# A change to a kernel

A Trainium2 kernel in raw Bass. Each change is traced through the code before it is run; then its result is given, and at the end why.

## The inputs

From the reference program:

~~~python
kernel_name = 'mk_seq_preln_d1_jaxref_r8_a04b74'
_drawn_inputs = setup_inputs
def setup_inputs(seed: int=0):
    np.random.seed(seed)
    _w = jnp.asarray
    def _L0_attn_setup():
        import jax, jax.numpy as jnp
        import numpy as np
        D_MODEL = 512
        N_HEADS = 32
        HEAD_DIM = D_MODEL // N_HEADS
        CLIP_QKV = 8.0
        ALIBI_BIAS_MAX = 8.0
        LN_EPS = 1e-05
        def _alibi_slopes(n_heads: int, bias_max: float) -> jnp.ndarray:
            next_pow2 = 2 ** int(np.ceil(np.log2(n_heads)))
            m = np.arange(1, next_pow2 + 1, dtype=np.float32) * (bias_max / next_pow2)
            slopes = 1.0 / np.power(2.0, m)
            if next_pow2 != n_heads:
                slopes = np.concatenate([slopes[1::2], slopes[::2]])[:n_heads]
            return jnp.asarray(slopes)
        def _layer_norm(x, w, b):
            mu = jnp.mean(x, axis=-1, keepdims=True)
            var = jnp.mean(jnp.square(x - mu), axis=-1, keepdims=True)
            return (x - mu) * jax.lax.rsqrt(var + LN_EPS) * w + b
        key = jax.random.key(seed)
        ks = jax.random.split(key, 3)
        B, S = (1, 256)
        hidden_states = jax.random.normal(ks[0], (B, S, D_MODEL), dtype=jnp.float32)
        Wqkv = jax.random.normal(ks[1], (3 * D_MODEL, D_MODEL), dtype=jnp.float32) * 0.02
        Wout = jax.random.normal(ks[2], (D_MODEL, D_MODEL), dtype=jnp.float32) * 0.02
        return {'hidden_states': hidden_states, 'Wqkv': Wqkv, 'q_ln_w': jnp.ones((D_MODEL,), jnp.float32), 'q_ln_b': jnp.zeros((D_MODEL,), jnp.float32), 'k_ln_w': jnp.ones((D_MODEL,), jnp.float32), 'k_ln_b': jnp.zeros((D_MODEL,), jnp.float32), 'Wout': Wout}
    _L0_attn_in = _L0_attn_setup()
    def _L0_ffn_setup():
        import jax, jax.numpy as jnp
        import numpy as np
        K, OUT, IN = (4, 512, 512)
        key = jax.random.key(seed)
        k1, k2, k3 = jax.random.split(key, 3)
        x = jax.random.normal(k1, (4, 256, IN), dtype=jnp.float32)
        bits = jax.random.randint(k2, (K, OUT, IN), 0, 2)
        bases = (2 * bits - 1).astype(jnp.int8)
        alphas = jax.random.uniform(k3, (K, OUT, 1), dtype=jnp.float32)
        return {'x': x, 'bases': bases, 'alphas': alphas}
    _L0_ffn_in = _L0_ffn_setup()
    _d = {'L0_attn_hidden_states': _L0_attn_in['hidden_states'], 'L0_attn_Wqkv': _L0_attn_in['Wqkv'], 'L0_attn_q_ln_w': _L0_attn_in['q_ln_w'], 'L0_attn_q_ln_b': _L0_attn_in['q_ln_b'], 'L0_attn_k_ln_w': _L0_attn_in['k_ln_w'], 'L0_attn_k_ln_b': _L0_attn_in['k_ln_b'], 'L0_attn_Wout': _L0_attn_in['Wout'], 'L0_ffn_bases': _L0_ffn_in['bases'], 'L0_ffn_alphas': _L0_ffn_in['alphas']}
    _x0 = _d['L0_attn_hidden_states']
    _d['L0_attn_hidden_states'] = jax.random.normal(jax.random.fold_in(jax.random.key(seed), 1), (2, 1024, 512), dtype=_x0.dtype)
    del _x0
    return _d
def setup_inputs(seed=0):
    import zlib
    import numpy as np
    out = dict(_drawn_inputs(seed))
    spreads = {'L0_attn_q_ln_w': (1.0, 0.6),
     'L0_attn_q_ln_b': (0.0, 0.8),
     'L0_attn_k_ln_w': (1.0, 0.6),
     'L0_attn_k_ln_b': (0.0, 0.8)}
    factors = {}
    for name, (base, spread) in spreads.items():
        noise = np.random.default_rng([zlib.crc32(name.encode()), seed]).standard_normal(out[name].shape)
        drawn = base * np.exp(spread * noise) if base else spread * noise
        out[name] = jnp.asarray(drawn.astype(out[name].dtype))
    for name, factor in factors.items():
        out[name] = (out[name] * factor).astype(out[name].dtype)
    return out
~~~

## The kernel

This version passes the check below. Parts that the changes do not touch are left out, as marked.

~~~python
from contextlib import ExitStack
import numpy as np
import concourse.bass as bass
from concourse import mybir
F32 = mybir.dt.float32
F32R = mybir.dt.float32r
BF16 = mybir.dt.bfloat16
ALU = mybir.AluOpType
ACT = mybir.ActivationFunctionType
AX = mybir.AxisListType
ds = bass.ds
P = 128
BANK = 512
D = 512
DC = D // P
BATCH, SEQ = 2, 1024
TILES = BATCH * SEQ // P
TPB = SEQ // P
HEADS, HD = 32, 16
G = 4
GROUPS = BATCH * HEADS // G
GPB = HEADS // G
VW = 32
CLIP = 8.0
EPS = 1e-5
# ... lines 26 to 41 stand in the diff
STACKS = 3
def unit_columns(u):
    half, kb = UNITS[u]
    first = max(kb * P, half * BANK)
    return first, (half + 1) * BANK - first
def is_diagonal(u):
    half, kb = UNITS[u]
    return kb * P >= half * BANK
# ... lines 50 to 59 left out
ENTRIES = exp_entries()
NE = len(ENTRIES)
assert all(ENTRIES[k][1][0] % PAIR == k % PAIR for k in range(NE))
UNIT_END = [max(k for k in range(NE) if ENTRIES[k][0] == u) for u in range(NU)]
EXP_RING = 3
EARLY = 14
# ... lines 66 to 71 left out
def entry_place(s):
    n, k = s // NE, s % NE
    return 1 + CYCLE * n + k + (k >= TURN_AT)
# ... lines 75 to 78 left out
    for hp in range(PAIR):
# ... lines 80 to 89 left out
PIECES = max_pieces()
NM = len(PIECES)
MAX_RING = 4
STATS = 3
def piece_plan():
    plan, at = [], [0] * PAIR
    for v in range(NE):
        half = (v + 1) % PAIR
        rest = unit_columns(ENTRIES[(v - EARLY) % NE][0])[1] == P and ENTRIES[(v - EARLY) % NE][0] // (NU // 2) == v % PAIR
        if rest or at[half] == NM:
            plan.append([])
        else:
            plan.append([(at[half], half)])
            at[half] += 1
    assert at == [NM] * PAIR
    return plan
PLAN = piece_plan()
TAKES = [take for step in PLAN for take in step]
TAKE_PLACE = {take: k for k, take in enumerate(TAKES)}
NTAKE = len(TAKES)
# ... lines 110 to 122 stand in the diff
            return stack.enter_context(nc.sbuf_tensor(name, shape, dt))
# ... lines 124 to 130 stand in the diff
    with ctx:
# ... lines 132 to 140 stand in the diff
        wout_hi = sb("wout_hi", [P, DC, D], F32R)
        wout_lo = sb("wout_lo", [P, DC, D], F32R)
        wffn_hi = sb("wffn_hi", [P, DC, D], F32R)
        wffn_lo = sb("wffn_lo", [P, DC, D], F32R)
# ... lines 145 to 157 stand in the diff
            qk_bias = sb("qk_bias", [P, 2, D])
            x_in = [sb(f"x_in{i}", [P, D]) for i in range(2)]
            xn = [sb(f"xn{i}", [P, D]) for i in range(2)]
            xt_hi = [sb(f"xt_hi{i}", [P, DC, P], F32R) for i in range(2)]
# ... lines 162 to 168 stand in the diff
            x_rs = [sb(f"x_rs{i}", [P, 1]) for i in range(2)]
            qk_stat = sb("qk_stat", [P, 2, 6])
# ... lines 171 to 173 left out
        sb = alloc(ctx)
        probs = [sb(f"probs{i}", [P, G, BANK]) for i in range(P_SLOTS)]
# ... lines 176 to 183 stand in the diff
            bases_sb = sb("bases_sb", [P, 4, DC, D], BF16)
            alpha_sb = sb("alpha_sb", [P, 4, D])
            wffn_sum = sb("wffn_sum", [P, DC, D])
        sb = alloc(ctx)
        o_in = [sb(f"o_in{i}", [P, DC, P]) for i in range(2)]
        inv_in = [sb(f"inv_in{i}", [P, P]) for i in range(2)]
        sums = sb("sums", [P, BATCH, HEADS * SEQ // P])
        inv = sb("inv", [P, BATCH, HEADS * SEQ // P])
# ... lines 192 to 203 left out
        ps = ctx.enter_context(nc.psum_tensor("ps", [P, 8, BANK], F32))
        XT_BANK, QK_BANK, V_BANK, QKT_BANK = 0, (1, 3), 5, 6
        EXP_BANK, PV_BANK, MAX_BANK = 4, 7, 0
        O_BANK, YT_BANK, FF_BANK = (0, 1), (2, 3), (4, 5)
        ident_zero, ident_ready, masks_loaded, stats_cleared = (
            sem("ident_zero"), sem("ident_ready"), sem("masks_loaded"), sem("stats_cleared"))
        eps_ready, ones_ready = sem("eps_ready"), sem("ones_ready")
        wqkv_loaded = [sem(f"w{n}_loaded") for n in "qkv"]
        gain_loaded, wout_loaded, bases_loaded, alphas_loaded = (
            sem("gain_loaded"), sem("wout_loaded"), sem("bases_loaded"), sem("alphas_loaded"))
        wqkv_hi_ready, wqkv_ready = sem("wqkv_hi_ready"), sem("wqkv_ready")
        wout_hi_ready, wout_ready = sem("wout_hi_ready"), sem("wout_ready")
        wffn_term_ready, wffn_summed = sem("wffn_term_ready"), sem("wffn_summed")
        wffn_hi_ready, wffn_ready = sem("wffn_hi_ready"), sem("wffn_ready")
        waits_passed = [sem("waits_passed_dve"), sem("waits_passed_pool")]
        x_loaded = [sem(f"x_loaded{i}") for i in range(2)]
        x_stats, x_var, x_dev, x_inv, x_normed = (
            sem("x_stats"), sem("x_var"), sem("x_dev"), sem("x_inv"), sem("x_normed"))
        xt_done, xt_hi_ready, xt_ready = sem("xt_done"), sem("xt_hi_ready"), sem("xt_ready")
        qk_done, v_done = sem("qk_done"), sem("v_done")
        qk_clipped, v_clipped = sem("qk_clipped"), sem("v_clipped")
# ... lines 225 to 231 stand in the diff
        v_loaded = [sem(f"v_loaded{i}") for i in range(2)]
        shift_loaded = [sem(f"shift_loaded{i}") for i in range(2)]
        max_scored, max_taken, max_joined, max_turned = (
            sem("max_scored"), sem("max_taken"), sem("max_joined"), sem("max_turned"))
        shift_hi_ready, shift_ready = sem("shift_hi_ready"), sem("shift_ready")
        scored, exp_done, masked, pv_done, o_ready = (
            sem("scored"), sem("exp_done"), sem("masked"), sem("pv_done"), sem("o_ready"))
        o_stored = [sem(f"o_stored{i}") for i in range(2)]
        o_loaded = [sem(f"o_loaded{i}") for i in range(2)]
        xr_loaded = [sem(f"xr_loaded{i}") for i in range(4)]
        sums_loaded, inverted, inv_stored = sem("sums_loaded"), sem("inverted"), sem("inv_stored")
        att_ready, att_hi_ready, att_lo_ready = (
            sem("att_ready"), sem("att_hi_ready"), sem("att_lo_ready"))
        proj_done, x2_ready = sem("proj_done"), sem("x2_ready")
        y_stats, y_var, y_dev, y_inv, y_normed = (
            sem("y_stats"), sem("y_var"), sem("y_dev"), sem("y_inv"), sem("y_normed"))
        yt_done, yt_hi_ready, yt_ready = sem("yt_done"), sem("yt_hi_ready"), sem("yt_ready")
        ff_done, y_ready = sem("ff_done"), sem("y_ready")
        y_stored = [sem(f"y_stored{i}") for i in range(2)]
        block = ctx.enter_context(nc.Block())
# ... lines 252 to 254 left out
        def wait_apart(eng, semaphore, value):
            eng.wait_ge(semaphore, value)
            eng.sem_inc(waits_passed[eng is nc.gpsimd], 1)
        def run_tiles(eng, step, first, last):
            run(eng, step, first, last)
        def run_steps(eng, step, first=FIRST_STEP):
            run(eng, step, first, LAST_STEP)
        def ring_free(eng, place):
            place -= EXP_RING
            if place < 0:
                return
            n, k = (place - 1) // CYCLE, (place - 1) % CYCLE
            if (place == 0 or k == TURN_AT) and n + 1 < GROUPS:
                eng.wait_ge(shift_hi_ready, 2 * (n + 2))
            else:
                eng.wait_ge(exp_done, NE * n + min(k + 1, NE) if k < TURN_AT else NE * n + k)
# ... lines 271 to 275 left out
        def _(sp):
# ... lines 277 to 283 left out
            sp.dma_start(mask_sb[:], masks).then_inc(masks_loaded, 16)
            for i in range(2):
                sp.dma_start(qk_gain[:, i, :], qk_w[i:i + 1, :].partition_broadcast(P)).then_inc(gain_loaded, 16)
                sp.dma_start(qk_bias[:, i, :], qk_b[i:i + 1, :].partition_broadcast(P)).then_inc(gain_loaded, 16)
            def tile_step(s):
                t = s + 3
                if 2 <= t < TILES:
                    sp.wait_ge(x_normed, t - 1)
                    sp.dma_start(x_in[t % 2][:], x[t]).then_inc(x_loaded[t % 2], 16)
                t = s
                if 0 <= t < TILES:
                    sp.wait_ge(v_clipped, t + 1)
                    sp.dma_start(v_dram[t // TPB, :, t % TPB, :, :].rearrange("g p n -> p g n"),
                                 v_ext[t % 2][:].rearrange("p (g h) n -> p g (h n)", g=GPB)
                                 ).then_inc(v_stored[t % 2], 16)
# ... lines 299 to 325 stand in the diff
                        sp.wait_ge(pv_done, NU * (n - 1))
                    sp.dma_start(v_sb[n % 2][:], v_dram.rearrange("b g k p n -> (b g) k p n")[n]
# ... lines 328 to 330 left out
                for n, half in ((s - 1, 1), (s, 0)):
                    if 0 <= n < GROUPS:
# ... lines 333 to 338 stand in the diff
                    store_inverses(0)
                    sp.wait_ge(inv_stored, 16)
# ... lines 341 to 347 left out
            def load_sums_of_tile(t):
                sp.dma_start(o_in[t % 2][:], o_dram[t // TPB, 0:HD, :, ds((t % TPB) * P, P)]
                             .rearrange("(c r) h t -> (r h) c t", c=DC)).then_inc(o_loaded[t % 2], 16)
                rows = inv_dram[t // TPB, :, ds((t % TPB) * P, P)]
                sp.dma_start(inv_in[t % 2][:], rows.rearrange("(a h) t -> a h t", a=1)
                             .broadcast_to([HD // DC, HEADS, P])).then_inc(o_loaded[t % 2], 16)
            def load_residual(t):
                sp.dma_start(x2[t % 4][:], x[t]).then_inc(xr_loaded[t % 4], 16)
            def load_sums(b):
                for half in range(2):
                    sp.wait_ge(o_stored[half], 16 * (GROUPS if b else GROUPS - 1 - half))
# ... lines 359 to 365 left out
            def output_step(s):
# ... lines 367 to 383 left out
                if s == 1:
                    sp.wait_ge(inv_stored, 16 * BATCH)
# ... lines 386 to 389 left out
        def _(pool):
# ... lines 391 to 399 left out
            def low_chunk(lo, whole, hi, hi_ready_, ready, c):
                pool.wait_ge(hi_ready_, c + 1)
# ... lines 402 to 407 stand in the diff
                        pool.wait_ge(gain_loaded, 4 * 16)
                    pool.wait_ge(qk_normed, t + 1)
# ... lines 410 to 448 stand in the diff
                    pool.dma_start(bases_sb[:, k, :, :],
                                   bases_t[k].rearrange("(c p) o -> p c o", p=P)).then_inc(bases_loaded, 16)
# ... lines 451 to 454 left out
            def sum_bases(c):
                for k in range(4):
                    to = wffn_sum[:, c, :] if k == 0 else wffn_term[:, k % 2, :]
                    done = 3 * c + max(k - 1, 0)
                    if done:
                        pool.wait_ge(wffn_summed, done)
                    pool.tensor_tensor(to, bases_sb[:, k, c, :], alpha_sb[:, k, :],
                                       ALU.mult).then_inc(wffn_term_ready, 1)
                    if k:
                        pool.wait_ge(wffn_term_ready, 4 * c + k + 1)
                        if done:
                            pool.wait_ge(wffn_summed, done)
                        pool.tensor_tensor(wffn_sum[:, c, :], wffn_sum[:, c, :], wffn_term[:, k % 2, :],
                                           ALU.add).then_inc(wffn_summed, 1)
            def exp_step(s):
# ... lines 470 to 489 stand in the diff
                    if s == WFFN_AT[c]:
# ... lines 491 to 494 left out
                if 0 <= s < GROUPS * NE:
                    u, heads = ENTRIES[s % NE]
                    weights = probs[(s // NE * NU + u) % P_SLOTS]
                    if is_diagonal(u) and heads[-1] % PAIR + len(heads) - 1:
# ... lines 499 to 508 left out
            def output_step(s):
                t = s + 3
                if 0 <= t < TILES:
# ... lines 512 to 518 left out
                    pool.tensor_tensor(att_lo[t % 2][:], att[t % 2][:], att_hi[t % 2][:].bitcast(F32),
                                       ALU.subtract).then_inc(att_lo_ready, 1)
            run_outputs(pool, output_step)
        @block.scalar
        def _(act):
            def high_weights(i):
                act.wait_ge(wqkv_loaded[i], 16)
                for c in range(DC):
                    mine = slice(i * D, (i + 1) * D)
                    act.activation(wqkv_hi[:, c, mine], wqkv_raw[:, c, mine], ACT.Copy).then_inc(wqkv_hi_ready, 1)
            act.wait_ge(eps_ready, 1)
            def tile_step(s):
                if s == -1:
                    high_weights(0)
                if s == 0:
                    high_weights(1)
                    high_weights(2)
                t = s + 1
                if 0 <= t < TILES:
                    act.wait_ge(xt_done, t + 1)
                    if t >= 2:
                        act.wait_ge(v_done, t - 1)
                    act.activation(xt_hi[t % 2][:].rearrange("p c t -> p (c t)"), ps[:, XT_BANK, :],
                                   ACT.Copy).then_inc(xt_hi_ready, 1)
                t = s - 2
                half = ds((t % 2) * P, P)
# ... lines 545 to 551 stand in the diff
                t = s + 2
# ... lines 553 to 558 stand in the diff
                    act.activation(qk_sd[t % 2][:], qk_mv[t % 2][:, :, 1], ACT.Sqrt, bias=eps[:]).then_inc(qk_dev, 1)
            run_tiles(act, tile_step, -2, TILES + 1)
            def exp_step(s):
                if s == GROUPS * NE:
                    high_attention(0)
                n = (s + NE - TURN_AT) // NE
                if s % NE == TURN_AT % NE and 0 <= n < GROUPS:
                    act.wait_ge(max_turned, n + 1)
                    turned = ps[0:G * TPB, EXP_BANK + turn_place(n) % EXP_RING, 0:P]
                    act.activation(shift[n % 2][:], turned, ACT.Copy, scale=-1.0).then_inc(shift_hi_ready, 1)
                    act.activation(shift_hi[n % 2][:], turned, ACT.Copy, scale=-1.0).then_inc(shift_hi_ready, 1)
                if 0 <= s < GROUPS * NE:
                    u, heads = ENTRIES[s % NE]
                    w = s // NE * NU + u
                    cols = unit_columns(u)[1]
                    act.wait_ge(scored, s + 1)
# ... lines 575 to 584 left out
                if s in WEIGHTS_AT:
# ... lines 586 to 588 left out
                    if c < DC:
                        act.activation(wout_hi[:, c, :], wout_raw[:, c, :], ACT.Copy).then_inc(wout_hi_ready, 1)
# ... lines 591 to 609 left out
            def output_step(s):
# ... lines 611 to 618 left out
                if 0 <= t < TILES:
# ... lines 620 to 622 left out
                    act.activation(yt_hi[t % 2][:].rearrange("p c t -> p (c t)"), ps[:, YT_BANK[t % 2], :],
                                   ACT.Copy).then_inc(yt_hi_ready, 1)
            run_outputs(act, output_step)
        @block.vector
        def _(dve):
            def low_weights(i):
                for c in range(DC):
                    mine = slice(i * D, (i + 1) * D)
                    dve.wait_ge(wqkv_hi_ready, DC * i + c + 1)
                    dve.tensor_tensor(wqkv_lo[:, c, mine], wqkv_raw[:, c, mine], wqkv_hi[:, c, mine].bitcast(F32),
                                      ALU.subtract).then_inc(wqkv_ready, 1)
            def tile_step(s):
# ... lines 635 to 640 left out
                if 0 <= t < TILES:
                    dve.wait_ge(xt_hi_ready, t + 1)
                    dve.tensor_tensor(xt_lo[t % 2][:].rearrange("p c t -> p (c t)"), ps[:, XT_BANK, :],
                                      xt_hi[t % 2][:].bitcast(F32).rearrange("p c t -> p (c t)"),
                                      ALU.subtract).then_inc(xt_ready, 1)
# ... lines 646 to 650 left out
                    dve.bn_aggr(x_mv[t % 2][:], x_stat[:]).then_inc(x_var, 1)
# ... lines 652 to 661 stand in the diff
                    dve.reciprocal(x_rs[t % 2][:], x_sd[t % 2][:]).then_inc(x_inv, 1)
# ... lines 663 to 665 left out
                    dve.tensor_scalar(xn[t % 2][:], x_in[t % 2][:], x_mv[t % 2][:, 0:1], x_rs[t % 2][:],
                                      ALU.subtract, ALU.mult).then_inc(x_normed, 1)
                t = s
                if 0 <= t < TILES:
                    dve.wait_ge(qk_done, t + 1)
                    if t >= 2:
                        dve.wait_ge(qkt_done, t - 1)
                    bank = QK_BANK[t % 2]
# ... lines 674 to 676 left out
                    for i in range(2):
                        dve.bn_stats(qk_stat[:, i, :], qk[t % 2][:, i, :]).then_inc(qk_stats, 1)
# ... lines 679 to 710 left out
            def take_max(n, m, half):
                segments, cols, z, diagonal = PIECES[m]
                bank = MAX_BANK + (NTAKE * n + TAKE_PLACE[m, half]) % MAX_RING
                scores = ps[:, bank, 0:len(segments) * cols]
                hp, i, _ = segments[0]
                mine = stats[n % 2][:, half, :, :, z]
# ... lines 717 to 773 left out
        def _(pe):
            def product(to, hi, lo, w_hi, w_lo):
                for c in range(DC):
                    pe.matmul(to, hi[:, c, :], w_hi[:, c, :], start=(c == 0), stop=False)
                    pe.matmul(to, hi[:, c, :], w_lo[:, c, :], start=False, stop=False)
                    last = pe.matmul(to, lo[:, c, :], w_hi[:, c, :], start=False, stop=(c == DC - 1))
                return last
            def turn(bank, rows):
                for c in range(DC):
                    last = pe.transpose(ps[:, bank, c * P:(c + 1) * P], rows[:, c * P:(c + 1) * P], ident[:])
                return last
            pe.wait_ge(ident_ready, 1)
            def tile_step(s):
                t = s + 1
                if 0 <= t < TILES:
                    pe.wait_ge(x_normed, t + 1)
                    if t >= 1:
                        pe.wait_ge(xt_ready, t)
                    turn(XT_BANK, xn[t % 2]).then_inc(xt_done, 1)
                t = s
                if 0 <= t < TILES:
                    pe.wait_ge(xt_ready, t + 1)
                    if t >= 2:
                        pe.wait_ge(qk_clipped, t - 1)
                    for i in range(2):
                        if t == 0:
                            pe.wait_ge(wqkv_ready, DC * (i + 1))
                        last = product(ps[:, QK_BANK[t % 2] + i, :], xt_hi[t % 2], xt_lo[t % 2],
                                       wqkv_hi[:, :, i * D:(i + 1) * D], wqkv_lo[:, :, i * D:(i + 1) * D])
                    last.then_inc(qk_done, 1)
                    if t == 0:
                        pe.wait_ge(wqkv_ready, DC * 3)
                    if t >= 1:
                        pe.wait_ge(v_clipped, t)
                    product(ps[:, V_BANK, :], xt_hi[t % 2], xt_lo[t % 2],
                            wqkv_hi[:, :, 2 * D:3 * D], wqkv_lo[:, :, 2 * D:3 * D]).then_inc(v_done, 1)
                t = s - 1
# ... lines 811 to 817 stand in the diff
                segments, cols, _, diagonal = PIECES[m]
# ... lines 819 to 825 stand in the diff
                    pe.wait_ge(max_taken, at - MAX_RING + 1)
                if diagonal:
                    mine = slice(half * HALF_ROWS, (half + 1) * HALF_ROWS)
# ... lines 829 to 863 stand in the diff
                first_q, cols = unit_columns(u)
                if u == 0:
                    pe.wait_ge(v_loaded[n % 2], 16 * (n // 2 + 1))
                if kb == 0 and 2 * n + half >= 1:
                    pe.wait_ge(o_ready, 2 * n + half)
                pe.wait_ge(exp_done, entries_to(w))
                if is_diagonal(u):
                    pe.wait_ge(masked, masks_before(w) + 2)
                to = first_q - half * BANK
                last_kb = (half + 1) * TPB // 2 - 1
                for j in range(G):
                    last = pe.matmul(ps[j * VW:(j + 1) * VW, PV_BANK, to:to + cols],
                                     v_sb[n % 2][:, kb, j * VW:(j + 1) * VW],
                                     probs[w % P_SLOTS][:, j, 0:cols],
                                     start=(kb == 0), stop=(kb == last_kb))
                last.then_inc(pv_done, 1)
            def exp_step(s):
# ... lines 881 to 903 stand in the diff
                exp_step(s)
            tile_step(TILES)
            run_steps(pe, exp_step, FIRST_STEP + EARLY_STEPS)
            pe.wait_ge(o_ready, 2 * GROUPS)
# ... lines 908 to 933 left out
def alibi_rows(bf16, order):
    steps = np.arange(1, HEADS + 1, dtype=np.float32) * (ALIBI_MAX / HEADS)
    slopes = (1.0 / np.power(2.0, steps)).astype(np.float32)
    bias = slopes[:, None].astype(np.float64) * np.arange(SEQ) / SCALE
    rows = np.ones((2, BIAS_ROWS + SHIFT_ROWS, HEADS, SEQ), dtype=bf16)
    for n in range(3):
        part = bias.astype(np.float32).astype(bf16)
# ... lines 941 to 956 stand in the diff
    import concourse.bacc as bacc
    from concourse.bass_utils import run_bass_kernel_spmd
    x = np.asarray(L0_attn_hidden_states)
    order = np.arange(HEADS).reshape(G, GPB).T.reshape(-1)
    wqkv = np.asarray(L0_attn_Wqkv).reshape(3, HEADS, HD, D).copy()
    wqkv[2] = wqkv[2, order]
    wout = np.asarray(L0_attn_Wout).reshape(D, HEADS, HD)[:, order]
    arrays = {
        "x": np.ascontiguousarray(x.reshape(TILES, P, D)),
        "wqkv_t": np.ascontiguousarray(wqkv.reshape(3 * D, D).T),
        "qk_w": np.stack([np.asarray(L0_attn_q_ln_w), np.asarray(L0_attn_k_ln_w)]),
        "qk_b": np.stack([np.asarray(L0_attn_q_ln_b), np.asarray(L0_attn_k_ln_b)]),
        "wout_t": np.ascontiguousarray(wout.transpose(2, 1, 0).reshape(D, D)),
# ... lines 970 to 975 stand in the diff
    args = [nc.dram_tensor(f"in_{k}", a.shape, mybir.dt.from_np(a.dtype), kind="ExternalInput").ap()
            for k, a in arrays.items()]
    out = nc.dram_tensor("out", (TILES, P, D), F32, kind="ExternalOutput").ap()
    build(nc, *args, out)
    r = run_bass_kernel_spmd(nc, [{f"in_{k}": a for k, a in arrays.items()}], core_ids=[0])
    return r.results[0]["out"].reshape(x.shape)
~~~

## The check

Each version is built for the chip and then run in the instruction-level simulator with its race detector on. The run must end, and the outputs must be finite and agree with the reference within bounds. A version can fail by a data race, a semaphore race, a deadlock, NaN or inf, wrong values, a read of memory that it has not written, or a refusal by the build. The simulator fills memory that was never written with NaN and refuses most reads of bytes that still belong to an earlier tile.

## Change 1, to the kernel above

~~~diff
--- before.py
+++ after.py
@@ -26,16 +26,16 @@
 SCALE = HD ** -0.5
 ALIBI_MAX = 8.0
 MASKED = -1e30
-TERMS = [(0, 0), (0, 1), (1, 0)]
-NT = len(TERMS)
+TERMS = [(0, 0), (0, 1), (1, 0), (1, 1), (0, 2), (2, 0)]
+NT = 3
 BIAS_ROWS = 6
 SHIFT_ROWS = 2
-MAX_K = NT * HD + BIAS_ROWS
-EXP_K = MAX_K + SHIFT_ROWS
+FIRST_K = NT * HD + BIAS_ROWS
+SECOND_K = NT * HD + SHIFT_ROWS
 PAIR = 2
 HALF_ROWS = P // PAIR
-STEP = P // HALF_ROWS
-assert EXP_K <= HALF_ROWS
+STEP_ROWS = HALF_ROWS - SECOND_K
+STEP = -(-P // (STEP_ROWS + 1))
 UNITS = [(h, kb) for h in range(2) for kb in range((h + 1) * TPB // 2)]
 NU = len(UNITS)
 P_SLOTS = 4
@@ -110,13 +110,14 @@
 FIRST_STEP = -NE - EARLY
 LAST_STEP = GROUPS * NE + PV_AFTER + COPY_AFTER
 EARLY_STEPS = 8
-STACKS_AT = 11
-LOADS = 12
+STACKS_AT = 14
+assert STACKS_AT - 2 >= TPB and STACKS_AT % 4 == 2
+STACK_LOADS = 2 * PAIR * 2 * NT + 2 * PAIR + PAIR
 WFFN_AT = [NE + NE // 3 + 2 * NE * c for c in range(DC)]
 WOUT_AT = [2 * NE + NE // 3 + 2 * NE * c for c in range(DC)]
 WEIGHTS_AT = [NE * 2 // 3 + 5 * c for c in range(DC)] + [(GROUPS - 2) * NE + 6 * c for c in range(DC)]
-MASK_COLS = 4 * P + G * HALF_ROWS
-def build(nc, x, wqkv_t, qk_w, qk_b, wout_t, bases_t, alphas, bias_rows, masks, out):
+MASK_COLS = 2 * P + G * HALF_ROWS
+def build(nc, x, wqkv_t, qk_w, qk_b, wout_t, bases_t, alphas, bias_rows, step_rows, masks, out):
     ctx = ExitStack()
     def alloc(stack):
         def sb(name, shape, dt=F32):
@@ -124,7 +125,7 @@
         return sb
     def sem(name):
         return ctx.enter_context(nc.semaphore(name))
-    parts_dram = nc.dram_tensor("parts_dram", [2, 2, PAIR, BATCH, GPB * HD, PAIR, SEQ], F32).ap()
+    parts_dram = nc.dram_tensor("parts_dram", [2, 3, PAIR, BATCH, GPB * HD, PAIR, SEQ], BF16).ap()
     v_dram = nc.dram_tensor("v_dram", [BATCH, GPB, TPB, P, G * VW], F32).ap()
     o_dram = nc.dram_tensor("o_dram", [BATCH, VW, HEADS, SEQ], F32).ap()
     inv_dram = nc.dram_tensor("inv_dram", [BATCH, HEADS, SEQ], F32).ap()
@@ -132,9 +133,8 @@
         sb = alloc(ctx)
         ident = sb("ident", [P, P])
         mask_sb = sb("mask_sb", [P, MASK_COLS], BF16)
-        step_k, step_q = mask_sb[:, 0:P], mask_sb[:, P:2 * P]
-        late_q = [mask_sb[:, (2 + h) * P:(3 + h) * P] for h in range(2)]
-        one_hot = mask_sb[:, 4 * P:MASK_COLS].rearrange("p (r t) -> p r t", r=G)
+        late_q = [mask_sb[:, h * P:(h + 1) * P] for h in range(2)]
+        one_hot = mask_sb[:, 2 * P:MASK_COLS].rearrange("p (r t) -> p r t", r=G)
         stats = [sb(f"stats{i}", [P, PAIR, PAIR, TPB, STATS]) for i in range(2)]
         peak = [sb(f"peak{i}", [P, G * TPB]) for i in range(2)]
         eps = sb("eps", [P, 1])
@@ -145,13 +145,14 @@
         wffn_term = sb("wffn_term", [P, 2, D])
         with ExitStack() as staging:
             sb = alloc(staging)
-            parts_second = sb("parts1", [P, 2, 2, DC, 2 * P], F32R)
+            parts_second = sb("parts1", [P, 3, 2, DC, 2 * P], BF16)
             wqkv_raw = sb("wqkv_raw", [P, DC, 3 * D])
         sb = alloc(ctx)
-        ring = [[sb(f"stack_{name}{i}", [P, PAIR, SEQ], F32R) for name in "qk"] for i in (2, 0, 1)]
-        stack_q, stack_k = [[ring[(i + 1) % STACKS][side] for i in range(STACKS)] for side in range(2)]
-        with ExitStack() as first:
-            sb = alloc(first)
+        ring = [[sb(f"{part}_{name}{i}", [P, PAIR, SEQ], BF16) for part in ("first", "second") for name in "qk"]
+                for i in (2, 0, 1)]
+        first_q, first_k, second_q, second_k = [[ring[(i + 1) % STACKS][side] for i in range(STACKS)] for side in range(4)]
+        with ExitStack() as projections:
+            sb = alloc(projections)
             wqkv_hi = sb("wqkv_hi", [P, DC, 3 * D], F32R)
             wqkv_lo = sb("wqkv_lo", [P, DC, 3 * D], F32R)
             qk_gain = sb("qk_gain", [P, 2, D])
@@ -162,7 +163,8 @@
             xt_lo = [sb(f"xt_lo{i}", [P, DC, P], F32R) for i in range(2)]
             qk = [sb(f"qk{i}", [P, 2, D]) for i in range(2)]
             v_ext = [sb(f"v_ext{i}", [P, HEADS, VW]) for i in range(2)]
-            parts = [sb("parts0", [P, 2, 2, DC, 2 * P], F32R), parts_second]
+            rest = sb("rest", [P, 2, DC, P])
+            parts = [sb("parts0", [P, 3, 2, DC, 2 * P], BF16), parts_second]
             x_stat = sb("x_stat", [P, 6])
             x_mv = [sb(f"x_mv{i}", [P, 2]) for i in range(2)]
             x_sd = [sb(f"x_sd{i}", [P, 1]) for i in range(2)]
@@ -176,8 +178,8 @@
         v_sb = [sb(f"v_sb{i}", [P, TPB, G * VW]) for i in range(2)]
         o_sb = [sb(f"o_sb{i}", [P, BANK]) for i in range(2)]
         shift = [sb(f"shift{i}", [G * TPB, P]) for i in range(2)]
-        shift_hi = [sb(f"shift_hi{i}", [G * TPB, P], F32R) for i in range(2)]
-        shift_lo = [sb(f"shift_lo{i}", [G * TPB, P], F32R) for i in range(2)]
+        shift_hi = [sb(f"shift_hi{i}", [G * TPB, P], BF16) for i in range(2)]
+        shift_lo = [sb(f"shift_lo{i}", [G * TPB, P], BF16) for i in range(2)]
         with ExitStack() as staging:
             sb = alloc(staging)
             wout_raw = sb("wout_raw", [P, DC, D])
@@ -225,7 +227,8 @@
         qk_stats, qk_var, qk_dev, qk_inv, qk_normed = (
             sem("qk_stats"), sem("qk_var"), sem("qk_dev"), sem("qk_inv"), sem("qk_normed"))
         qk_scaled, qk_ready = sem("qk_scaled"), sem("qk_ready")
-        qkt_done, hi_ready, lo_ready = sem("qkt_done"), sem("hi_ready"), sem("lo_ready")
+        qkt_done, hi_ready, rest_ready, mid_ready, lo_ready = (
+            sem("qkt_done"), sem("hi_ready"), sem("rest_ready"), sem("mid_ready"), sem("lo_ready"))
         v_stored = [sem(f"v_stored{i}") for i in range(2)]
         parts_stored = [sem(f"parts_stored{i}") for i in range(2)]
         stack_loaded = [sem(f"stack_loaded{i}") for i in range(STACKS)]
@@ -299,27 +302,64 @@
                 t = s - 2
                 if 0 <= t < TILES and t % 2:
                     sp.wait_ge(lo_ready, t + 1)
+                    sp.wait_ge(mid_ready, t + 1)
                     tt = t - 1
-                    for n in range(2):
+                    for n in range(3):
                         for i in range(2):
                             for half in range(PAIR):
                                 sp.dma_start(
                                     parts_dram[i, n, half, tt // TPB, :, :, ds((tt % TPB) * P, 2 * P)],
-                                    parts[t // 2 % 2][:, n, i, :, :].bitcast(F32)
+                                    parts[t // 2 % 2][:, n, i, :, :]
                                     .rearrange("p (a e) t -> p e a t", a=PAIR)[:, half]
                                     ).then_inc(parts_stored[t // 2 % 2], 16)
             def projections_over():
                 for i in range(2):
-                    sp.wait_ge(parts_stored[i], 8 * 16 * TILES // 4)
+                    sp.wait_ge(parts_stored[i], 12 * 16 * TILES // 4)
                     sp.wait_ge(v_stored[i], 16 * TILES // 2)
                 sp.wait_ge(qkt_done, TILES)
             def load_last_weights():
                 for k in range(4):
                     sp.dma_start(alpha_sb[:, k, :], alphas[k:k + 1, :].partition_broadcast(P)).then_inc(alphas_loaded, 16)
                 sp.dma_start(wout_raw[:], wout_t.rearrange("(c p) o -> p c o", p=P)).then_inc(wout_loaded, 16)
-            run_tiles(sp, tile_step, -1, TILES + 1)
+            def load_stack(n):
+                loaded = stack_loaded[n % STACKS]
+                b, g = n // GPB, n % GPB
+                if n < STACKS:
+                    for i, dst in ((0, second_q), (1, second_k)):
+                        for half in range(PAIR):
+                            at = half * HALF_ROWS + SECOND_K
+                            sp.dma_start(dst[n][at:at + STEP_ROWS, :, :], step_rows[i]).then_inc(loaded, 16)
+                for i, dst in ((0, first_q), (1, first_k), (0, second_q), (1, second_k)):
+                    second = dst is second_q or dst is second_k
+                    for half in range(PAIR):
+                        at = half * HALF_ROWS
+                        for r in range(NT):
+                            term = TERMS[r + NT * second][i]
+                            sp.dma_start(dst[n % STACKS][at + r * HD:at + (r + 1) * HD, :, :],
+                                         parts_dram[i, term, half, b, g * HD:(g + 1) * HD]).then_inc(loaded, 16)
+                        at += NT * HD
+                        if not second:
+                            sp.dma_start(dst[n % STACKS][at:at + BIAS_ROWS, :, :],
+                                         bias_rows[i, g, half, 0:BIAS_ROWS]).then_inc(loaded, 16)
+                        elif i == 1:
+                            sp.dma_start(dst[n % STACKS][at:at + SHIFT_ROWS, :, :],
+                                         bias_rows[i, g, half, BIAS_ROWS:BIAS_ROWS + SHIFT_ROWS]).then_inc(loaded, 16)
+            def tile_step_and_stacks(s):
+                tile_step(s)
+                if s == STACKS_AT:
+                    for i in range(2):
+                        sp.wait_ge(parts_stored[i], 12 * 16 * (STACKS_AT - 2) // 4)
+                    sp.wait_ge(wqkv_ready, 3 * DC)
+                    for n in range(2):
+                        load_stack(n)
+            run_tiles(sp, tile_step_and_stacks, -1, TILES + 1)
             projections_over()
             def group_step(s):
+                n = s + 2
+                if 2 <= n < GROUPS:
+                    if n >= STACKS:
+                        sp.wait_ge(scored, NE * (n - STACKS + 1))
+                    load_stack(n)
                 n = s + 1
                 if 0 <= n < GROUPS:
                     if n >= 2:
@@ -333,6 +373,15 @@
                         sp.wait_ge(o_ready, 2 * n + half + 1)
                         sp.dma_start(o_dram[n // GPB, :, ds((n % GPB) * G, G), half * BANK:(half + 1) * BANK]
                                      .rearrange("r j t -> j r t"), o_sb[half][:]).then_inc(o_stored[half], 16)
+                n = s + 1
+                if 0 <= n < GROUPS:
+                    sp.wait_ge(shift_ready, n + 1)
+                    for r, part in ((0, shift_hi), (1, shift_lo)):
+                        for half in range(PAIR):
+                            row = half * HALF_ROWS + NT * HD + r
+                            sp.dma_start(second_q[n % STACKS][row:row + 1, :, :].rearrange("p a t -> p (a t)"),
+                                         part[n % 2][half * PAIR * TPB:(half + 1) * PAIR * TPB, :]
+                                         ).then_inc(shift_loaded[n % 2], 16)
                 if s == GROUPS - 2:
                     load_sums(0)
                 if s == GROUPS - 1:
@@ -402,6 +451,13 @@
                 pool.tensor_tensor(lo[:, c, :], whole[:, c, :], hi[:, c, :].bitcast(F32),
                                    ALU.subtract).then_inc(ready, 1)
             def tile_step(s):
+                t = s - 2
+                if 0 <= t < TILES:
+                    pool.wait_ge(mid_ready, t + 1)
+                    half = ds((t % 2) * P, P)
+                    pair = parts[t // 2 % 2]
+                    pool.tensor_tensor(pair[:, 2, :, :, half], rest[:], pair[:, 1, :, :, half],
+                                       ALU.subtract).then_inc(lo_ready, 1)
                 t = s
                 if 0 <= t < TILES:
                     if t == 0:
@@ -410,39 +466,7 @@
                     pool.tensor_tensor(qk[t % 2][:], qk[t % 2][:], qk_gain[:], ALU.mult).then_inc(qk_scaled, 1)
                     pool.wait_ge(qk_scaled, t + 1)
                     pool.tensor_tensor(qk[t % 2][:], qk[t % 2][:], qk_bias[:], ALU.add).then_inc(qk_ready, 1)
-            def load_stack(n, k):
-                i, half, which = k // 6, k // 3 % PAIR, k % 3
-                dst = (stack_q, stack_k)[i][n % STACKS]
-                at = half * HALF_ROWS
-                b, g = n // GPB, n % GPB
-                mine = parts_dram[i, :, half, b, g * HD:(g + 1) * HD]
-                if which == 0:
-                    at += i * 2 * HD
-                    src = mine[0]
-                    rows = HD
-                elif which == 1:
-                    at += (1 - i) * HD
-                    src = mine
-                    rows = 2 * HD
-                else:
-                    at += NT * HD
-                    rows = BIAS_ROWS + (SHIFT_ROWS if i == 1 else 0)
-                    src = bias_rows[i, g, half, 0:rows]
-                pool.dma_start(dst[at:at + rows, :, :], src).then_inc(stack_loaded[n % STACKS], 16)
-            def tile_step_and_stacks(t):
-                tile_step(t)
-                if t == STACKS_AT:
-                    for i in range(2):
-                        pool.wait_ge(parts_stored[i], 8 * 16 * TPB // 4)
-                    pool.wait_ge(wqkv_ready, 3 * DC)
-                if t >= STACKS_AT:
-                    for k in range(LOADS // 2):
-                        at = (t - STACKS_AT) * (LOADS // 2) + k
-                        if at < 2 * LOADS:
-                            load_stack(at // LOADS, at % LOADS)
-            run_tiles(pool, tile_step_and_stacks, 0, TILES - 1)
-            for i in range(2):
-                pool.wait_ge(parts_stored[i], 8 * 16 * TILES // 4)
+            run_tiles(pool, tile_step, 0, TILES + 1)
             def load_bases():
                 pool.wait_ge(v_loaded[0], 16)
                 for k in range(4):
@@ -470,20 +494,8 @@
                 n = (s + NE - TURN_AT) // NE
                 if s % NE == TURN_AT % NE and 0 <= n < GROUPS:
                     pool.wait_ge(shift_hi_ready, 2 * (n + 1))
-                    pool.tensor_tensor(shift_lo[n % 2][:], shift[n % 2][:], shift_hi[n % 2][:].bitcast(F32),
+                    pool.tensor_tensor(shift_lo[n % 2][:], shift[n % 2][:], shift_hi[n % 2][:],
                                        ALU.subtract).then_inc(shift_ready, 1)
-                    pool.wait_ge(shift_ready, n + 1)
-                    for r, part in ((0, shift_hi), (1, shift_lo)):
-                        for half in range(PAIR):
-                            row = half * HALF_ROWS + MAX_K + r
-                            pool.dma_start(stack_q[n % STACKS][row:row + 1, :, :].rearrange("p a t -> p (a t)"),
-                                           part[n % 2][half * PAIR * TPB:(half + 1) * PAIR * TPB, :].bitcast(F32)
-                                           ).then_inc(shift_loaded[n % 2], 16)
-                n, k = s // NE + 2, s % NE
-                if 2 <= n < GROUPS and k < LOADS:
-                    if n >= STACKS and k == 0:
-                        pool.wait_ge(scored, NE * (n - STACKS + 1))
-                    load_stack(n, k)
                 if s == -EARLY:
                     load_bases()
                 for c in range(DC):
@@ -545,7 +557,7 @@
                 if 0 <= t < TILES:
                     act.wait_ge(qkt_done, t + 1)
                     if t >= 4 and t % 2 == 0:
-                        act.wait_ge(parts_stored[t // 2 % 2], 8 * 16 * (t // 4))
+                        act.wait_ge(parts_stored[t // 2 % 2], 12 * 16 * (t // 4))
                     act.activation(parts[t // 2 % 2][:, 0, :, :, half],
                                    ps[:, QKT_BANK:QKT_BANK + 2, :].rearrange("p i (c t) -> p i c t", c=DC),
                                    ACT.Copy).then_inc(hi_ready, 1)
@@ -553,6 +565,10 @@
                 if 0 <= t < TILES:
                     act.wait_ge(x_var, t + 1)
                     act.activation(x_sd[t % 2][:], x_mv[t % 2][:, 1:2], ACT.Sqrt, bias=eps[:]).then_inc(x_dev, 1)
+                t = s - 2
+                if 0 <= t < TILES:
+                    act.wait_ge(rest_ready, t + 1)
+                    act.activation(parts[t // 2 % 2][:, 1, :, :, half], rest[:], ACT.Copy).then_inc(mid_ready, 1)
                 t = s
                 if 0 <= t < TILES:
                     act.wait_ge(qk_var, t + 1)
@@ -652,10 +668,12 @@
                 t = s - 2
                 if 0 <= t < TILES:
                     dve.wait_ge(hi_ready, t + 1)
-                    pair, half = parts[t // 2 % 2], ds((t % 2) * P, P)
-                    dve.tensor_tensor(pair[:, 1, :, :, half],
+                    if t >= 1:
+                        dve.wait_ge(lo_ready, t)
+                    dve.tensor_tensor(rest[:],
                                       ps[:, QKT_BANK:QKT_BANK + 2, :].rearrange("p i (c t) -> p i c t", c=DC),
-                                      pair[:, 0, :, :, half].bitcast(F32), ALU.subtract).then_inc(lo_ready, 1)
+                                      parts[t // 2 % 2][:, 0, :, :, ds((t % 2) * P, P)],
+                                      ALU.subtract).then_inc(rest_ready, 1)
                 t = s + 2
                 if 0 <= t < TILES:
                     dve.wait_ge(x_dev, t + 1)
@@ -811,7 +829,7 @@
                 if 0 <= t < TILES:
                     pe.wait_ge(qk_ready, t + 1)
                     if t >= 1:
-                        pe.wait_ge(lo_ready, t)
+                        pe.wait_ge(rest_ready, t)
                     turn(QKT_BANK, qk[t % 2][:, 0, :])
                     turn(QKT_BANK + 1, qk[t % 2][:, 1, :]).then_inc(qkt_done, 1)
             def score_max(n, m, half):
@@ -819,7 +837,7 @@
                 at = NTAKE * n + TAKE_PLACE[m, half]
                 bank = MAX_BANK + at % MAX_RING
                 if TAKE_PLACE[m, half] == 0:
-                    pe.wait_ge(stack_loaded[n % STACKS], LOADS * 16 * (n // STACKS + 1))
+                    pe.wait_ge(stack_loaded[n % STACKS], 16 * (4 + STACK_LOADS * (n // STACKS + 1)))
                 if at < MAX_RING:
                     pe.wait_ge(qk_clipped, TILES - (at < MAX_RING - 1))
                 else:
@@ -829,35 +847,42 @@
                     for h in range(2):
                         pe.matmul(ps[:, bank, :].rearrange("p (r h t) -> p r h t", r=G, h=2)[:, :, h, :],
                                   late_q[h][mine, :], one_hot[mine, :, :], start=(h == 0), stop=False)
-                rows = slice(half * HALF_ROWS, half * HALF_ROWS + MAX_K)
+                rows = slice(half * HALF_ROWS, half * HALF_ROWS + FIRST_K)
                 for r, (hp, i, key) in enumerate(segments):
                     last = pe.matmul(ps[:, bank, r * cols:(r + 1) * cols],
-                                     stack_q[n % STACKS][rows, hp, i * P:(i + 1) * P],
-                                     stack_k[n % STACKS][rows, hp, key:key + cols],
+                                     first_q[n % STACKS][rows, hp, i * P:(i + 1) * P],
+                                     first_k[n % STACKS][rows, hp, key:key + cols],
                                      start=not diagonal, stop=not diagonal or r == len(segments) - 1)
                 last.then_inc(max_scored, 1)
-            def score(s):
+            def score(s, second):
                 n = s // NE
                 u, heads = ENTRIES[s % NE]
-                first_q, cols = unit_columns(u)
+                at_q, cols = unit_columns(u)
                 kb = UNITS[u][1]
-                place = entry_place(s)
-                bank = EXP_BANK + place % EXP_RING
+                bank = EXP_BANK + entry_place(s) % EXP_RING
                 if s % NE == 0:
                     pe.wait_ge(shift_loaded[n % 2], 64 * (n // 2 + 1))
-                ring_free(pe, place)
-                for r, j in enumerate(heads):
-                    half, hp = j % PAIR, j // PAIR
-                    rows = slice(half * HALF_ROWS, half * HALF_ROWS + EXP_K)
-                    last = pe.matmul(ps[:, bank, r * cols:(r + 1) * cols],
-                                     stack_k[n % STACKS][rows, hp, kb * P:(kb + 1) * P],
-                                     stack_q[n % STACKS][rows, hp, first_q:first_q + cols],
-                                     start=True, stop=not is_diagonal(u))
-                    if is_diagonal(u):
-                        rows = slice(half * HALF_ROWS, (half + 1) * HALF_ROWS)
-                        last = pe.matmul(ps[:, bank, r * cols:r * cols + P], step_k[rows, :], step_q[rows, :],
-                                         start=False, stop=True)
-                last.then_inc(scored, 1)
+                if not second:
+                    ring_free(pe, entry_place(s))
+                def product(stack_k, stack_q, rows, r, start, stop, first, last):
+                    return pe.matmul(ps[:, bank, r * cols + first:r * cols + last],
+                                     stack_k[n % STACKS][rows, heads[r] // PAIR, kb * P:(kb + 1) * P],
+                                     stack_q[n % STACKS][rows, heads[r] // PAIR, at_q + first:at_q + last],
+                                     start=start, stop=stop)
+                at = heads[0] % PAIR * HALF_ROWS
+                first_rows, second_rows = slice(at, at + FIRST_K), slice(at, at + SECOND_K)
+                if not second:
+                    product(first_k, first_q, first_rows, 0, True, False, 0, cols)
+                    return
+                for r in range(len(heads)):
+                    if r > 0:
+                        product(first_k, first_q, first_rows, r, True, False, 0, cols)
+                    past = P if is_diagonal(u) else 0
+                    if past:
+                        done = product(second_k, second_q, slice(at, at + HALF_ROWS), r, False, past == cols, 0, past)
+                    if past < cols:
+                        done = product(second_k, second_q, second_rows, r, False, True, past, cols)
+                done.then_inc(scored, 1)
             def weigh(w):
                 u, n = w % NU, w // NU
                 half, kb = UNITS[u]
@@ -881,23 +906,25 @@
                 n = (s + NE - TURN_AT) // NE
                 if s % NE == TURN_AT % NE and 0 <= n < GROUPS:
                     if n == 0:
-                        pe.wait_ge(lo_ready, TILES)
+                        pe.wait_ge(rest_ready, TILES)
                         pe.wait_ge(v_clipped, TILES)
                     ring_free(pe, turn_place(n))
                     pe.wait_ge(max_joined, n + 1)
                     pe.transpose(ps[0:G * TPB, EXP_BANK + turn_place(n) % EXP_RING, 0:P],
                                  peak[n % 2][:], ident[:]).then_inc(max_turned, 1)
                 if 0 <= s < GROUPS * NE:
-                    score(s)
+                    score(s, False)
+                v, n = (s + EARLY) % NE, (s + EARLY) // NE + 1
+                if 0 <= n < GROUPS:
+                    for m, half in PLAN[v]:
+                        score_max(n, m, half)
+                if 0 <= s < GROUPS * NE:
+                    score(s, True)
                 e = s - PV_AFTER
                 if 0 <= e < GROUPS * NE:
                     u = ENTRIES[e % NE][0]
                     if e % NE == UNIT_END[u]:
                         weigh(e // NE * NU + u)
-                v, n = (s + EARLY) % NE, (s + EARLY) // NE + 1
-                if 0 <= n < GROUPS:
-                    for m, half in PLAN[v]:
-                        score_max(n, m, half)
             run_tiles(pe, tile_step, -1, TILES - 1)
             pe.wait_ge(masks_loaded, 16)
             for s in range(FIRST_STEP, FIRST_STEP + EARLY_STEPS):
@@ -941,16 +968,19 @@
         bias = bias - part.astype(np.float64)
         rows[1, 2 * n] = part
         rows[0, 2 * n + 1] = -part
-    rows = rows[:, :, order].astype(np.float32).reshape(2, BIAS_ROWS + SHIFT_ROWS, GPB, PAIR, PAIR, SEQ)
+    rows = rows[:, :, order].reshape(2, BIAS_ROWS + SHIFT_ROWS, GPB, PAIR, PAIR, SEQ)
     return np.ascontiguousarray(rows.transpose(0, 2, 4, 1, 3, 5))
+def step_rows(bf16):
+    block = np.arange(SEQ) % P // STEP
+    level = np.arange(1, STEP_ROWS + 1)[:, None]
+    rows = np.stack([np.where(level > block, MASKED, 0.0), np.where(level == block, 1.0, 0.0)])
+    return np.ascontiguousarray(np.broadcast_to(rows[:, :, None, :], (2, STEP_ROWS, PAIR, SEQ)).astype(bf16))
 def mask_rows(bf16):
     p = np.arange(HALF_ROWS)[:, None]
     t = np.arange(P)[None, :]
-    step_k = np.where((p + 1 == t // STEP) & (p + 1 < HALF_ROWS), 1.0, 0.0)
-    step_q = np.where(p + 1 > t // STEP, MASKED, 0.0)
     late = [np.where(t < p + h * HALF_ROWS, MASKED, 0.0) for h in range(2)]
     one_hot = np.tile(np.eye(HALF_ROWS), (1, G))
-    return np.tile(np.concatenate([step_k, step_q] + late + [one_hot], axis=1), (PAIR, 1)).astype(bf16)
+    return np.tile(np.concatenate(late + [one_hot], axis=1), (PAIR, 1)).astype(bf16)
 def kernel(L0_attn_hidden_states, L0_attn_Wqkv, L0_attn_q_ln_w, L0_attn_q_ln_b, L0_attn_k_ln_w,
            L0_attn_k_ln_b, L0_attn_Wout, L0_ffn_bases, L0_ffn_alphas):
     import ml_dtypes
@@ -970,6 +1000,7 @@
         "bases_t": np.ascontiguousarray(np.asarray(L0_ffn_bases).transpose(0, 2, 1)),
         "alphas": np.ascontiguousarray(np.asarray(L0_ffn_alphas)[:, :, 0]),
         "bias_rows": alibi_rows(ml_dtypes.bfloat16, order),
+        "step_rows": step_rows(ml_dtypes.bfloat16),
         "masks": mask_rows(ml_dtypes.bfloat16),
     }
     nc = bacc.Bacc("TRN2", target_bir_lowering=False, num_devices=1)
~~~

### Trace

1. Hunks, in order.
- Constants: six `TERMS`, `NT = 3`, FIRST_K = 54, SECOND_K = 50, STEP_ROWS = 14, STEP = ceil(128/15) = 9.
- `STACKS_AT = 14`, STACK_LOADS = 30, MASK_COLS = 512; `step_rows` argument; `parts_dram` becomes three BF16 parts.
- SBUF: BF16 `parts`, four BF16 stack tensors per slot, new `rest`, BF16 `shift_hi/lo`.
- Semaphores: `rest_ready`, `mid_ready` added.
- SP: stores 12 parts per tile pair, and takes over stack and shift loads.
- Pool: writes the third part; loses the stack loads and its final `parts_stored` wait.
- ACT: writes the middle part. DVE: writes `rest`.
- PE: waits on `rest_ready`; the score is split into two products with `score_max` between them, and `weigh` moves last.
- Host: `step_rows` array, smaller `masks`, BF16 `bias_rows`.

2. Space and aliasing. `parts1` is 3·2·4·256·2 = 12288 B (was 16384); `wqkv_raw` is 24576 B. The ring is 12 × 4096 = 48 KiB, as before. `parts0` 12 KiB plus `rest` 4 KiB replaces 16 KiB, so there is no growth. In allocation order slot 2 covers 0–16K, over all of `parts1` and 4K of `wqkv_raw`; slot 0 covers 16–32K and slot 1 32–48K, over `wqkv_raw` only. Does an early load of slots 0 and 1 overwrite live data? `sp.wait_ge(wqkv_ready, 3 * DC)` follows the DVE reads, which themselves followed ACT's. Slot 2 loads in `group_step(0)`, after `projections_over()` has waited 12·16·4 = 768 on both `parts_stored`.

3. Split of q and k. ACT writes part 0; DVE writes `rest` = PSUM − part 0 after `hi_ready`; ACT writes part 1 from `rest`; Pool writes part 2 after `mid_ready`. Is `rest`, a single buffer, overwritten early? `dve.wait_ge(lo_ready, t)` needs Pool's earlier read, and Pool came after ACT's read. Shapes are [128,2,4,128] throughout, with one PSUM input on DVE and none on Pool. QKT banks are free at `rest_ready`, since DVE's read follows ACT's and nothing later reads PSUM there.

4. Does this chain lock? At s = 6: DVE `rest` of tile 4 needs `lo_ready` 4, which Pool gave in step 5. ACT mid 4 needs that `rest`; `x_sd` stands before it. Pool step 6 does lo 4, then waits `qk_normed` 7, which needs ACT's `qk_sd`, after mid. No edge points back. At s = 17 tile 15 needs PE's `tile_step(TILES)`, behind eight early steps; these need stacks 0 and 1 (SP step 14, no need of PE step 16) and DVE takes. DVE's placement of those takes is left out, but its read of tile 15 in step 17 had the same PE dependence before.

5. Stores. At s = 13 SP stores tiles 10 and 11, the sixth pair, three per buffer. At s = 14 it waits 12·16·12//4 = 576 = 3·192 on each: exactly all issued increments. Groups 0 and 1 read batch 0, tiles 0–7, all stored; later stores touch batch 1. ACT at t = 4 waits 192, the completion of pair 0. SP waits both `mid_ready` and `lo_ready` before the 12 DMAs.

6. Load counts. Per group: 4 destinations × 2 halves × 3 = 24, bias 4, ones 2, total 30. First use of a slot adds 4. `16 * (4 + STACK_LOADS * (n // STACKS + 1))` gives 544 for n = 0, 1024 for n = 3 and 2944 for n = 15, each the full sum, as full completion requires by the Trainium skill's DMA page. Reload of slot n % 3 waits `scored >= NE*(n-2)`, so group n−3 is wholly read.

7. Rows read. The first product reads 0–53: 48 terms and 6 bias rows. The second reads 0–49, or 0–63 on the diagonal: 48 terms, shift (q) or ones (k) in 48–49, steps in 50–63. Every row has a writer, and the step rows persist through reloads. Is slot 2 missed? n = 2 < STACKS, so it gets them. `shift_loaded` gets 4 × 16 = 64 per group, matching PE's wait.

8. Step mask. A key in block b has a one at level b; a query has −1e30 where level > its block. Blocks run 0–14 and levels 1–14, so later blocks are masked and key block 0 never needs it. Only the first 128 columns use rows 50–63, which suits the modulo 128. The same-block remainder, now up to 8 future keys, falls to Pool's mask, whose body is left out; scores of scale 0.25 over 16 normalised dimensions keep exp far from overflow.

9. PSUM bits. Could one head's `start=True` clear another's partial sum? Head r = 0 starts the bank, then gets its second products with start False; only then does r = 1 start. The Trainium skill says start clears bits over the whole bank, not data, so head 0's finished values survive. The interleaved `score_max` goes to banks 0–3, the score to 4–6. One `at = heads[0] % PAIR` serves all heads; the asserted alternation of first heads and two masks per diagonal unit fit entries such as (0,2), (1,3). `done` is bound in both branches.

10. Reordered PE steps. `score_max` now precedes `scored` and `weigh`. It waits for a take four earlier, hence at least about four steps back, whose DVE step precedes this `weigh`. COPY_AFTER is not printed, but one step of shift is within the ring. `ring_free` still precedes the first write of the bank.

11. SP order in `group_step(s)`: scored NE·s, v load, o store needing `o_ready` 2s+1, then shift of group s+1. Could the o store block the shift that PE needs at step NE·(s+1)? Half 0 is weighed first, since `weigh` waits `o_ready` at 2n+half; it spans 4+4+2+2 = 12 of 40 entries. So that output falls inside group s, barring a very large unseen delay.

12. Removed Pool wait. `load_bases` waits `v_loaded[0]`, issued after `projections_over()`. `shift_lo` lies over `wqkv_lo`; Pool reaches it through `shift_hi_ready`, itself after a PE transpose issued behind all projection products, and PE matmuls complete in order. ACT's overwrite of shift buffers follows PE's `shift_loaded` wait for group n.

13. Types. Every new DMA is BF16 to BF16, so none casts on SP. Score operands are BF16 on both sides; six terms restore about fp32 accuracy. The rounded shift cancels between numerator and sum. Host argument order matches `build`; mask columns 0–255 and 256–511 match the slices.

14. Weighing. No fault found. The riskiest access is the score accumulation split around `score_max`, closed by completing r = 0 before `product(first_k, first_q, first_rows, r, True, ...)`. Next is SP's serial order, resting on unseen delays. The forecast is a pass.

Verdict before the run: it passes the check (chance of passing: 83 in 100).

### Result

The version passed the check. It also gave the right result on a Trainium2 chip.

## Why change 1 passed

A near version failed with a semaphore race:

~~~text
SemaphoreRace: PE (I-6770) waits for semaphore $153 stack_loaded0 >= 512, which can be met by SP (I-207) (incremented it to 16), SP (I-208) (incremented it to 32), SP (I-209) (incremented it to 48), SP (I-210) (incremented it to 64), SP (I-211) (incremented it to 80), SP (I-212) (incremented it to 96), SP (I-213) (incremented it to 112), SP (I-214) (incremented it to 128), SP (I-215) (incremented it to 144), SP (I-216) (incremented it to 160), SP (I-217) (incremented it to 176), SP (I-218) (incremented it to 192), SP (I-219) (incremented it to 208), SP (I-220) (incremented it to 224), SP (I-221) (incremented it to 240), SP (I-222) (incremented it to 256), SP (I-223) (incremented it to 272),  [cut]
~~~

From that version to this one (the hunks that bear on the fault; 2 others are left out):

~~~diff
--- before.py
+++ after.py
@@ -113,5 +113,5 @@
 STACKS_AT = 14
 assert STACKS_AT - 2 >= TPB and STACKS_AT % 4 == 2
-STACK_LOADS = 2 * PAIR * (2 * NT + 1)
+STACK_LOADS = 2 * PAIR * 2 * NT + 2 * PAIR + PAIR
 WFFN_AT = [NE + NE // 3 + 2 * NE * c for c in range(DC)]
 WOUT_AT = [2 * NE + NE // 3 + 2 * NE * c for c in range(DC)]
~~~

The riskiest count is the threshold on `stack_loaded`. In `load_stack` the term loads are 4 destinations × 2 halves × 3 = 24. The bias branch adds 2 destinations × 2 halves = 4, and `elif i == 1` adds 2 for `second_k` alone. That is 30, and `2 * PAIR * 2 * NT + 2 * PAIR + PAIR` is 24 + 4 + 2 = 30. The first use of a slot adds 4 step loads, so PE waits for 16·(4 + 30) = 544, the full sum.

The near version had `2 * PAIR * (2 * NT + 1)` = 4·7 = 28, hence 16·32 = 512, the value in the message. If its loads were the ones printed here, 34 DMAs raise that semaphore to 544, so any 32 of them could meet 512 while two had not landed; the message lists SP increments that can meet the wait. The rule comes from the message and agrees with the Trainium skill's DMA page: only the full count says that all data landed.

Two other hunks between these versions are not printed; they are given as not bearing on the fault.

The trace in hindsight. Step 6 decided it: its 30, 544, 1024 and 2944 recount correctly, and 544 is exactly what the near version's 512 missed. Step 5's 576 and step 9's bank argument also hold.

One detail of step 4 is wrong, without effect on its conclusion: the eight early steps call `score_max` with n = 0 alone, so they need stack 0 and not stack 1. Step 11's "4+4+2+2 = 12 of 40 entries" rests on the left-out `exp_entries`, and its "barring a very large unseen delay" on left-out constants; the pass settles that SP's serial order does not lock in the simulator. Steps 4 and 10 rested on left-out DVE lines and COPY_AFTER, and step 8 on Pool's left-out mask; the pass closes these for the check. The chip run gave the right result.

To carry over. When DMA loads onto one semaphore are regrouped, recount each branch of the loader, including loads made only on a slot's first use or for one side, and require the wait to count every load whose data is read after it and every increment that is ordered neither after the wait nor after the increments it counts.
